# A change to a kernel

A Trainium2 kernel in raw Bass. Each change is traced through the code before it is run; then its result is given, and at the end why.

## The inputs

From the reference program:

~~~python
kernel_name = 'mk_adj_ffn_d4_adj_256_5ec9c3'
~~~

The reference program's inputs, by name, type and shape:

~~~text
x: float32 [1024, 256]
adj: int32 [1024, 1024]
L0_gnn_neigh: float32 [1024, 256]
L0_gnn_edge_emb: float32 [100000, 32]
L0_gnn_Wx1: float32 [256, 32]
L0_gnn_bx1: float32 [32]
L0_gnn_Wx2: float32 [32, 32]
L0_gnn_bx2: float32 [32]
L0_gnn_Wn1: float32 [256, 32]
L0_gnn_bn1: float32 [32]
L0_gnn_Wn2: float32 [32, 32]
L0_gnn_bn2: float32 [32]
L0_gnn_We: float32 [32, 32]
L0_gnn_be: float32 [32]
L0_gnn_Wv: float32 [256, 128]
L0_gnn_bv: float32 [128]
L0_gnn_Wfe: float32 [32, 128]
L0_gnn_bfe: float32 [128]
L0_gnn_Wfx: float32 [256, 128]
L0_gnn_bfx: float32 [128]
L0_ffn_gate_w: float32 [256, 16]
L0_ffn_gate_b: float32 [16]
L0_ffn_w1: float32 [16, 256, 512]
L0_ffn_b1: float32 [16, 512]
L0_ffn_w2: float32 [16, 512, 256]
L0_ffn_b2: float32 [16, 256]
L0_ffn_gamma: float32 [256]
L0_ffn_beta: float32 [256]
L1_gnn_W: float32 [256, 256]
L1_gnn_a_src: float32 [4, 64]
L1_gnn_a_dst: float32 [4, 64]
L1_ffn_gate_w: float32 [256, 8]
L1_ffn_gate_b: float32 [8]
L1_ffn_W1: float32 [8, 256, 512]
L1_ffn_b1: float32 [8, 512]
L1_ffn_W2: float32 [8, 512, 256]
L1_ffn_b2: float32 [8, 256]
L2_gnn_w1: float32 [256, 256]
L2_gnn_w2: float32 [256, 256]
L2_gnn_w3: float32 [256, 256]
L2_gnn_bias: float32 [256]
L2_ffn_Wr: float32 [256, 8]
L2_ffn_W1s: float32 [256, 1024]
L2_ffn_b1s: float32 [1024]
L2_ffn_W2s: float32 [1024, 256]
L2_ffn_b2s: float32 [256]
L2_ffn_W1p: float32 [8, 256, 1024]
L2_ffn_b1p: float32 [8, 1024]
L2_ffn_W2p: float32 [8, 1024, 256]
L2_ffn_b2p: float32 [8, 256]
L3_gnn_W: float32 [256, 256]
L3_gnn_a: float32 [512, 1]
L3_gnn_wtrans: float32 [512, 256]
L3_ffn_gate_w: float32 [256, 16]
L3_ffn_gate_b: float32 [16]
L3_ffn_w1: float32 [16, 256, 512]
L3_ffn_w2: float32 [16, 256, 512]
L3_ffn_w3: float32 [16, 512, 256]
~~~

## The kernel

This version passes the check below. Parts that the changes do not touch are left out, as marked.

~~~python
import concourse.bass as bass
from concourse import mybir
from contextlib import ExitStack
P = 128
N = 1024
NT = N // P
D = 256
DC = D // P
EPS = 1e-5
MASKED = -1e30
UN_NARROW, UN_WIDE = 4, 2
HEAD = 2
def build(nc, A, out):
# ... lines 14 to 25 left out
    with top:
        def keep(name, shape, dt=F32):
            return top.enter_context(nc.sbuf_tensor(name, shape, dt))
# ... lines 29 to 32 left out
        ident = keep("ident", [P, P])
# ... lines 34 to 46 left out
        more = keep("more", [1, 1], I32)
        table = keep("table", [P, 32 + UN_NARROW], U32)
        dest = keep("dest", [P, 32], U32)
        own = keep("own", [P, 32])
# ... lines 51 to 56 left out
        class Phase:
            def __init__(self, name, side="left"):
                self.name, self.side, self.ctx = name, side, ExitStack()
            def __enter__(self):
                return self
            def sb(self, name, shape, dt=F32):
                return self.ctx.enter_context(nc.sbuf_tensor(f"{self.name}_{name}", shape, dt, side=self.side))
            def ps(self, name, shape, dt=F32):
                return self.ctx.enter_context(nc.psum_tensor(f"{self.name}_{name}", shape, dt))
            def sem(self, name):
                sems.append(nc.alloc_semaphore(f"{self.name}_{name}"))
                return sems[-1]
# ... lines 69 to 116 left out
        class RowNorm:
            def __init__(self, ph, tp):
                self.tp = tp
                self.linked, self.raised = ph.sem("norm_linked"), ph.sem("norm_raised")
                self.var_ready, self.rstd_ready = ph.sem("norm_var"), ph.sem("norm_rstd")
                self.xn_ready, self.turned, self.xnT_ready = ph.sem("norm_xn"), ph.sem("norm_turned"), ph.sem("norm_xnT")
# ... lines 123 to 137 left out
            def turn(self, pe, t):
                n = len(self.tp)
                pe.wait_ge(self.xn_ready, t + 1)
                if t >= n:
                    pe.wait_ge(self.xnT_ready, t - n + 1)
                for c in range(DC):
                    ins = nc.tensor.transpose(self.tp[t % n][:, c, :], xn[:, t, c * P:(c + 1) * P], ident[:, :])
                ins.then_inc(self.turned, 1)
# ... lines 146 to 149 left out
        class Front(RowNorm):
            def __init__(self, ph, E, gw_name, gb_name, tp, psl, batches=None, raised_here=(NT - 1,)):
                super().__init__(ph, tp)
                self.raised_here, self.links = raised_here, 0
                self.batches = batches or [[t] for t in range(NT)]
                self.E, self.gw_name, self.gb_name = E, gw_name, gb_name
                self.psl = psl
                self.gw = ph.sb("front_gw", [P, DC, E])
                self.gb = ph.sb("front_gb", [P, E]) if gb_name else None
                self.loaded = ph.sem("front_loaded")
                self.summed, self.ranked, self.stored = ph.sem("front_summed"), ph.sem("front_ranked"), ph.sem("front_stored")
                self.ALL = 32 if gb_name else 16
            def load(self, sp):
                sp.dma_start(self.gw[:, :, :], A[self.gw_name].rearrange("(c p) n -> p c n", p=P)).then_inc(self.loaded, 16)
                if self.gb_name:
                    sp.dma_start(self.gb[:, :], A[self.gb_name].unsqueeze(0).to_broadcast([P, self.E]))\
                        .then_inc(self.loaded, 16)
# ... lines 167 to 222 left out
        class WeightedSum:
            def __init__(self, ph, room):
                K = 2
                self.K = K
                self.yg = [room[t % len(room)][:, t // len(room) * K * D:(t // len(room) + 1) * K * D]
                           .rearrange("p (k d) -> p k d", d=D) for t in range(NT)]
                self.loaded = [ph.sem(f"y_loaded{t}") for t in range(NT)]
                self.ready = ph.sem("sum_ready")
            def load(self, sp):
                y_v = y_rows[0:self.K * N, :].rearrange("(k t p) d -> p t k d", p=P, t=NT)
                for t in range(NT):
                    sp.dma_start(self.yg[t], y_v[:, t, :, :]).then_inc(self.loaded[t], 16)
            def add(self, dve, link, t, acc, base):
                dve.wait_ge(self.loaded[t], 16)
                link(nc.vector.scalar_tensor_tensor(out=acc, in0=self.yg[t][:, 0, :], scalar=wts[:, 0, t:t + 1],
                                                    in1=base, op0=ALU.mult, op1=ALU.add))
                nc.vector.scalar_tensor_tensor(out=acc, in0=self.yg[t][:, 1, :], scalar=wts[:, 1, t:t + 1],
                                               in1=acc, op0=ALU.mult, op1=ALU.add).then_inc(self.ready, 1)
        class LastLayer:
            base, arena = x, None
# ... lines 243 to 246 left out
            def sync(self, sp):
                o_v = out.rearrange("(t p) d -> p t d", p=P)
                for t in range(NT):
                    sp.wait_ge(self.sums.ready, t + 1)
# ... lines 251 to 264 left out
        class Handover:
            base, arena = x, None
# ... lines 267 to 272 left out
            def rows(self, dve, link):
                for t in range(NT + 1):
                    if t < NT:
                        self.sums.add(dve, link, t, x[:, t, :], x[:, t, :])
                        dve.wait_ge(self.sums.ready, t + 1)
# ... lines 278 to 283 left out
        def constants_gpsimd(pool, iota_i, iota_pi, made):
# ... lines 285 to 288 left out
            link(nc.gpsimd.affine_select(out=ident[:, :], in_=ident[:, :], compare_op=ALU.not_equal, fill=1.0,
                                         base=0, pattern=[[-1, P]], channel_multiplier=1))
            link(nc.gpsimd.memset(before_b[:, :], 1.0))
            link(nc.gpsimd.affine_select(out=before_b[:, :], in_=before_b[:, :], compare_op=ALU.is_gt, fill=0.0,
                                         base=0, pattern=[[1, P]], channel_multiplier=-1))
# ... lines 294 to 315 left out
        def attention(block, ph, heads, slope, lowest, rows, rest, values, width, finish,
# ... lines 317 to 321 left out
            pT = [ph.sb(f"pT{n}", [P, NT, P]) for n in range(2)]
            small = ph.sb("small", [P, 4, units])
            gm, bent, b1, b2 = (small[:, n, :] for n in range(4))
# ... lines 325 to 328 left out
            sloped, shifted, turned = ph.sem("sloped"), ph.sem("shifted"), ph.sem("turned")
# ... lines 330 to 335 left out
            def _(dve):
# ... lines 337 to 346 left out
                def shift(u):
                    dve.wait_ge(sloped, u + 1)
                    if u >= 2:
                        dve.wait_ge(turned, 2 * (u - 1))
# ... lines 351 to 371 left out
            def _(pool):
                link = linker(pool, pool_done)
                for u in range(units):
# ... lines 375 to 379 left out
                    nc.gpsimd.tensor_tensor(b2[:, c], b1[:, c], rest[:, c], ALU.subtract).then_inc(biased, 1)
# ... lines 381 to 385 left out
            def _(act):
# ... lines 387 to 392 left out
                def exp_of(u):
                    for hf in range(2):
                        act.wait_ge(turned, 2 * u + hf + 1)
# ... lines 396 to 418 left out
            def _(pe):
                if "tensor" in extra:
                    extra["tensor"](pe)
                def turn(u):
                    pe.wait_ge(shifted, u + 1)
                    for hf in range(2):
                        if u >= deep:
                            pe.wait_ge(exped, 2 * (u - deep) + hf + 1)
                        for c in range(hf * NT // 2, (hf + 1) * NT // 2):
                            ins = nc.tensor.transpose(tp[u % deep][:, c, :], lm[u % 2][:, c * P:(c + 1) * P],
                                                      ident[:, :])
                        ins.then_inc(turned, 1)
                def weigh(u):
                    k, part = divmod(u, group)
# ... lines 433 to 455 left out
        def attend(block, ph, front, heads, slope, lowest, rows, rest, values, width, finish, scores, done, free=0,
                   settle=None, more=(), group=1, behind=4, wait=0):
# ... lines 458 to 555 left out
        def graph0(gate_of):
            HID, OUT, ED = 32, 128, 32
            with Phase("g0") as ph:
# ... lines 559 to 564 left out
                with Phase("p0") as pp:
# ... lines 566 to 612 left out
                    def _(sp):
                        sp.dma_start(x[:, :, :], A["x"].rearrange("(t p) d -> p t d", p=P)).then_inc(x_loaded, 16)
# ... lines 615 to 619 left out
                        for t in range(NT):
                            sp.dma_start(adj[:, t, :], A["adj"][t * P:(t + 1) * P, :]).then_inc(adj_loaded[t], 16)
# ... lines 622 to 773 left out
        class BeforeGraph1(Handover):
            H, DH, SLOPE, EARLY = 4, 64, 0.2, 5
            base = xn
            def __init__(self, ph):
                H, DH = self.H, self.DH
                self.rest = ph.sb("rest", [P, NT, H])
                self.dst = ph.sb("dst", [P, H, N])
                self.V = ph.sb("V", [P, NT, H, DH + 1])
                self.w = ph.sb("w", [P, DC, D])
                self.wr = ph.sb("wr", [P, DC, D])
                self.a = ph.sb("a", [P, DC, 2])
                self.a_parted, self.parted = ph.sb("a_parted", [P, DC, 2, 2]), ph.sem("parted")
                self.wa = ph.sb("wa", [P, DC, H])
                self.wab = ph.sb("wab", [P, DC, H, P])
                self.weights_loaded, self.post_loaded = ph.sem("weights_loaded"), ph.sem("post_loaded")
                self.shifted = ph.sem("shifted")
                self.folded, self.spread = ph.sem("folded"), ph.sem("spread")
                self.columns, self.valued = ph.sem("columns"), ph.sem("valued")
                self.columns_kept, self.values_kept = ph.sem("columns_kept"), ph.sem("values_kept")
# ... lines 793 to 803 left out
            def prefetch(self, sp):
                sp.dma_start(self.w[:, :, :], A["L1_gnn_WT"].rearrange("(c p) n -> p c n", p=P)).then_inc(self.weights_loaded, 16)
                sp.dma_start(self.wr[:, :, :], A["L1_gnn_W"].rearrange("(c p) n -> p c n", p=P)).then_inc(self.weights_loaded, 16)
                sp.dma_start(self.a[:, :, :].rearrange("p c k -> p (c k)"), A["L1_gnn_aT"]).then_inc(self.weights_loaded, 16)
                for dst, name in ((self.gamma, "L0_ffn_gamma"), (self.beta, "L0_ffn_beta")):
                    sp.dma_start(dst[:, :], A[name].unsqueeze(0).to_broadcast([P, D])).then_inc(self.post_loaded, 16)
# ... lines 810 to 824 left out
            def tensor(self, pe):
# ... lines 826 to 834 left out
                pe.wait_ge(self.sums.ready, 1)
# ... lines 836 to 843 left out
            def project(self, pe, t):
                H = self.H
# ... lines 846 to 853 left out
                ins.then_inc(self.columns, 1)
# ... lines 855 to 868 left out
            def scalar(self, act):
                H, DH, SLOPE = self.H, self.DH, self.SLOPE
                nc.scalar.activation(spent[:, :], power[:, 0, :], ACT.Exp)
                def keep(t):
                    act.wait_ge(self.columns, t + 1)
                    nc.scalar.activation(self.dst[:, :, t * P:(t + 1) * P], self.pd[t % 2][:, :, :], ACT.Copy)\
                        .then_inc(self.columns_kept, 1)
                    act.wait_ge(self.valued, t + 1)
                    ins = nc.scalar.activation(self.rest[:, t, :], self.pv[t % 2][:, D:D + H], ACT.Copy, scale=1.0 - SLOPE)
                    if t < self.EARLY:
                        ins = self.keep_values(self.pv[t % 2][:, 0:D], t)
                    ins.then_inc(self.values_kept, 1)
# ... lines 881 to 885 left out
            def vector_idle(self, dve):
                H, DH = self.H, self.DH
# ... lines 888 to 890 left out
                for k in range(2):
                    part = slice(k * DH, (k + 1) * DH)
# ... lines 893 to 895 left out
            def vector(self, dve):
# ... lines 897 to 901 left out
                def summed(t):
                    z = self.z[:, t, :]
                    self.sums.add(dve, link, t, z, xn[:, t, 0:D])
                    dve.wait_ge(self.sums.ready, t + 1)
# ... lines 906 to 930 left out
        def graph1(before, gate_of):
            H, DH, SLOPE = before.H, before.DH, before.SLOPE
            rest, dst, V = before.rest, before.dst, before.V
            with Phase("g1") as ph:
                r, part = ph.sb("r", [P, NT, H, 1]), [ph.sb(f"part{n}", [P, H, DH]) for n in range(2)]
# ... lines 936 to 955 left out
                attend(block, ph, front, H, SLOPE, lambda u: False, lambda u: dst[:, u % H, :],
                          rest[:, :, :].rearrange("p t h -> p (t h)"),
                          lambda u, c: V[:, c, u % H, :], DH + 1, finish, None, lambda t: (t + 1) * H + 4,
                       more={"tensor": project, "scalar_first": place}, group=H, behind=5, wait=2)
        class BeforeGraph2(Handover):
            KINDS, AHEAD = 3, 1
            def __init__(self, ph):
                KINDS, size = self.KINDS, NT * self.KINDS * D
                self.arena = ph.sb("arena", [P, size], F32R)[:, :]
                self.high = ph.sb("high", [P, NT, KINDS, D], F32R)
                self.low = self.arena.rearrange("p (t v d) -> p t v d", t=NT, v=KINDS)
                self.w, self.bias = ph.sb("w", [P, DC, KINDS, D]), ph.sb("bias", [P, D])
                self.adjT = [ph.sb(f"adjT{n}", [P, NT, P], I32) for n in range(2)]
                self.mask = [ph.sb(f"mask{n}", [P, KINDS, NT, P], F32R) for n in range(2)]
                self.pso = [ph.ps(f"pso{n}", [P, D]) for n in range(2)]
                self.loaded, self.masked = ph.sem("loaded"), ph.sem("masked")
                self.adjT_loaded = [ph.sem(f"adjT_loaded{n}") for n in range(2)]
                self.multiplied, self.rounded, self.split = ph.sem("multiplied"), ph.sem("rounded"), ph.sem("split")
# ... lines 974 to 977 left out
            def prefetch(self, sp):
                for v in range(self.KINDS):
                    sp.dma_start(self.w[:, :, v, :], A[f"L2_gnn_w{v + 1}"].rearrange("(c p) n -> p c n", p=P))\
                        .then_inc(self.loaded, 16)
                sp.dma_start(self.bias[:, :], A["L2_gnn_bias"].unsqueeze(0).to_broadcast([P, D])).then_inc(self.loaded, 16)
# ... lines 983 to 1001 left out
            def tensor(self, pe):
                pe.wait_ge(self.loaded, 16 * (self.KINDS + 1))
# ... lines 1004 to 1025 left out
            def scalar(self, act):
                for t in range(NT + 1):
                    if t < NT:
                        self.norm.place(act, t)
                    if t >= 1:
                        act.wait_ge(self.multiplied, t)
                        pair, last = self.psh[(t - 1) % 2]
                        nc.scalar.activation(self.high[:, t - 1, 0:2, :], pair, ACT.Copy)
                        nc.scalar.activation(self.high[:, t - 1, 2:3, :], last, ACT.Copy).then_inc(self.rounded, 1)
# ... lines 1035 to 1038 left out
            def vector(self, dve):
                link = linker(dve, self.linked)
                def lower(t):
                    dve.wait_ge(self.rounded, t + 1)
                    pair, last = self.psh[t % 2]
# ... lines 1044 to 1046 left out
                for t in range(NT + 3):
                    if 1 <= t <= NT:
                        self.norm.norm(dve, t - 1)
                    if t < NT:
                        self.sums.add(dve, link, t, x[:, t, :], x[:, t, :])
                        dve.wait_ge(self.sums.ready, t + 1)
# ... lines 1053 to 1055 left out
        def graph2(before, gate_of, own_weights):
            first = before.AHEAD
            with Phase("g2") as ph:
# ... lines 1059 to 1061 left out
                masked, summed, added, biased = ph.sem("masked"), ph.sem("summed"), ph.sem("added"), ph.sem("biased")
                vd, own_loaded = ph.sem("vd"), ph.sem("own_loaded")
# ... lines 1064 to 1066 left out
                def _(sp):
                    for t in range(2, NT):
# ... lines 1069 to 1071 left out
                        if t == 3:
                            front.load(sp)
                            for buf, src in own_weights:
                                sp.dma_start(buf, src).then_inc(own_loaded, 16)
                    front.store(sp)
                @block.tensor
                def _(pe):
                    for t in range(NT):
                        if t >= 2:
                            pe.wait_ge(masked, t - 1)
                            pe.wait_ge(added, t - 1)
                        if t >= first:
                            for c in range(NT):
                                ins = before.product(t, c)
                            ins.then_inc(summed, 1)
# ... lines 1087 to 1102 left out
                def _(dve):
# ... lines 1104 to 1107 left out
                    for t in range(NT):
                        if t >= 1 and t + 1 < NT:
                            dve.wait_ge(adjT_loaded[(t + 1) % 2], 16 * ((t + 1) // 2))
                            if t > first:
                                dve.wait_ge(summed, t - first)
# ... lines 1113 to 1117 left out
                        if t >= first:
                            dve.wait_ge(summed, t + 1 - first)
                        nc.vector.tensor_tensor(x[:, t, :], x[:, t, :], before.pso[t % 2][:, :], ALU.add).then_inc(added, 1)
                        dve.wait_ge(added, t + 1)
# ... lines 1122 to 1127 left out
        class BeforeGraph3(Handover):
            EARLY = NT // 2
            def __init__(self, ph, room):
                self.V = room
                self.projected, self.placed = ph.sem("projected"), ph.sem("placed")
                self.rest = ph.sb("rest", [P, NT, 2])
                self.dst = ph.sb("dst", [P, 2, N])
                self.wt = ph.sb("wt", [P, DC, 2, D])
                self.wT = ph.sb("wT", [P, DC, D])
                self.a = ph.sb("a", [P, 2, DC])
                self.wa = ph.sb("wa", [P, DC, 2])
                self.wab = ph.sb("wab", [P, DC, P])
                self.weights_loaded, self.wt_loaded = ph.sem("weights_loaded"), ph.sem("wt_loaded")
                self.folded, self.spread = ph.sem("folded"), ph.sem("spread")
                self.columns, self.owns, self.kept = ph.sem("columns"), ph.sem("owns"), ph.sem("dst_kept")
# ... lines 1143 to 1148 left out
            def prefetch(self, sp):
                sp.dma_start(self.wT[:, :, :], A["L3_gnn_WT"].rearrange("(f p) d -> p f d", p=P)).then_inc(self.weights_loaded, 16)
                sp.dma_start(self.a[:, :, :].rearrange("p k f -> p (k f)"), A["L3_gnn_aT"]).then_inc(self.weights_loaded, 16)
# ... lines 1152 to 1156 left out
            def tensor(self, pe):
# ... lines 1158 to 1166 left out
                for t in range(NT + 1):
                    if t < NT:
                        self.norm.turn(pe, t)
                    if t >= 1:
# ... lines 1171 to 1175 left out
                        if t % (NT // 2) == 0:
                            ins.then_inc(self.columns, 1)
# ... lines 1178 to 1210 left out
            def keep(self, act, hf):
                act.wait_ge(self.columns, hf + 1)
                ps, q = self.half(hf)
                nc.scalar.activation(self.dst[:, 0, q], ps, ACT.Copy).then_inc(self.kept, 1)
            def vector(self, dve):
# ... lines 1216 to 1225 left out
                for hf in range(2):
                    dve.wait_ge(self.kept, hf + 1)
# ... lines 1228 to 1233 left out
        def graph3(before, gate_of):
            SLOPE = 0.2
            rest, dst, V = before.rest, before.dst, before.V
            with Phase("g3") as ph:
# ... lines 1238 to 1282 left out
                attend(block, ph, front, 2, SLOPE, lambda u: u % 2 == 1, lambda u: dst[:, u % 2, :],
# ... lines 1284 to 1286 left out
                       more={"tensor": project, "scalar_early": place, "scalar_step": scalar_step,
                             "scalar_end": lambda act: exp_step(NT - 1, act), "vector_step": vector_step,
                             "vector_end": lambda dve, link: elu(NT - 1, dve, link)})
        def gate(ph, L, E, all_probs, un, function, spare, room, dense):
# ... lines 1291 to 1295 left out
            both = ph.sb("both", [P, NT + 1, E], BF16)
            filled, tiles = ph.sb("filled", [P, E], U32), ph.sb("tiles", [P, E], U32)
            base = ph.sb("base", [P, E])
# ... lines 1299 to 1326 left out
            tiles_known, rows_known, turns_known = ph.sem("tiles_known"), ph.sem("rows_known"), ph.sem("turns_known")
# ... lines 1328 to 1356 left out
            def scalar_column(act):
                act.wait_ge(on_tiles, 1)
                nc.scalar.activation(token[:, :, 1, :], on_tile[:, :, :], ACT.Copy, scale=iota_p[:, :]).then_inc(weighted, 1)
                nc.scalar.activation(spent[:, :], power[:, 0, :], function)
            links = []
            def vector_onehots(dve):
# ... lines 1363 to 1372 left out
            def vector_slots(dve):
# ... lines 1374 to 1383 left out
                nc.vector.tensor_scalar(more[:, :], turns[0:1, :], float(-HEAD), None, ALU.add).then_inc(turns_known, 1)
# ... lines 1385 to 1395 left out
            def vector_tiles(dve):
# ... lines 1397 to 1402 left out
            def vector_columns(dve):
                link = links[0]
# ... lines 1405 to 1415 left out
            def vector_rows(dve):
                link = links[0]
# ... lines 1418 to 1421 left out
                nc.vector.tensor_scalar(table[:, 0:R], row[:, :], N - 1, None, ALU.bitwise_and).then_inc(rows_known, 1)
            def vector_experts(dve):
                link = links[0]
                link(nc.vector.tensor_reduce(et[:, :], past[:, :, :], AX.X, ALU.add))
                nc.vector.tensor_scalar(etab[0:1, 0:R], et[:, :], float(E - 1), None, ALU.min).then_inc(tiles_known, 1)
            def vector_dest(dve):
                link = linker(dve, ph.sem("dest_linked"))
                link(nc.vector.scalar_tensor_tensor(out=none[:, :], in0=row[:, :], scalar=0.0, in1=own[:, 0:R],
# ... lines 1430 to 1435 stand in the diff
                else:
                    link(nc.vector.tensor_scalar(den[:, 1, :], den[:, 0, :], 1.0, None, ALU.add))
                link(nc.vector.reciprocal(wts[:, 0, :], den[:, 1, :]))
                link(nc.vector.tensor_tensor(wts[:, 1, :], den[:, 0, :], wts[:, 0, :], ALU.mult))
                if dense:
                    for k in range(2):
                        ins = nc.vector.tensor_tensor(nth[:, k, :, :], oh[:, k, :, :], bc(wts[:, k, :].unsqueeze(2), [P, NT, E]),
                                                      ALU.mult)
                    link(ins)
# ... lines 1445 to 1451 stand in the diff
                self.E, self.name, self.pT = E, name, pT
                self.rows, self.turned_rows = ph.sb("dense", [P, NT, E]), ph.sb("denseT", [E, N])
                self.b2 = ph.sb("b2", [E, D])
                self.ready, self.turned, self.kept = ph.sem("dense_ready"), ph.sem("dense_turned"), ph.sem("dense_kept")
                self.loaded, self.summed, self.added = ph.sem("b2_loaded"), ph.sem("bias_summed"), ph.sem("bias_added")
            def load(self, sp):
                sp.dma_start(self.b2[:, :], A[self.name][0:self.E, :]).then_inc(self.loaded, 16)
            def turn(self, pe, n):
                if n >= 2:
                    pe.wait_ge(self.kept, n - 1)
                for part in range(DC):
                    ins = nc.tensor.transpose(self.pT[n % 2][0:self.E, part, :], self.rows[:, n * DC + part, :], ident[:, :])
                ins.then_inc(self.turned, 1)
            def keep(self, act):
                for n in range(NT // DC):
                    act.wait_ge(self.turned, n + 1)
                    nc.scalar.activation(self.turned_rows[:, n * DC * P:(n + 1) * DC * P].rearrange("e (c q) -> e c q", c=DC),
                                         self.pT[n % 2][0:self.E, :, :], ACT.Copy).then_inc(self.kept, 1)
            def sum(self, pe):
                pe.wait_ge(self.loaded, 16)
                pe.wait_ge(self.kept, NT // DC)
                for t in range(NT):
                    if t >= 2:
                        pe.wait_ge(self.added, t - 1)
                    nc.tensor.matmul(self.pT[t % 2][:, :, :].rearrange("p c q -> p (c q)"), self.turned_rows[:, t * P:(t + 1) * P],
                                     self.b2[:, :], start=True, stop=True).then_inc(self.summed, 1)
                pe.wait_ge(self.added, NT)
            def add(self, dve, target):
                for t in range(NT):
# ... lines 1481 to 1486 stand in the diff
                self.h_hi, self.h_lo, self.w2_hi, self.w2_lo, self.ys = h_hi, h_lo, w2_hi, w2_lo, ys
                self.loaded = loaded
                self.risen, self.ready, self.rounded = ph.sem("own_risen"), ph.sem("own_ready"), ph.sem("own_rounded")
                self.split, self.fallen, self.kept = ph.sem("own_split"), ph.sem("own_fallen"), ph.sem("own_kept")
                self.w_rounded, self.w_split = ph.sem("own_w_rounded"), ph.sem("own_w_split")
            def rise(self, pe, k):
                F = self.FC * P
                if k == 0:
                    pe.wait_ge(self.loaded, 48)
                if k >= 2:
                    pe.wait_ge(self.ready, k - 1)
                for f in range(self.FC):
                    for c in range(DC):
                        ins = nc.tensor.matmul(self.pH[k % 2][:, f, :], w1_own[:, c * F + f * P:c * F + (f + 1) * P],
                                               xnT[:, c, k * P:(k + 1) * P], start=(c == 0), stop=(c == DC - 1))
                ins.then_inc(self.risen, 1)
            def fall(self, pe, k):
                pe.wait_ge(self.w_split, 1)
                pe.wait_ge(self.split, k + 1)
                if k >= 2:
                    pe.wait_ge(self.kept, k - 1)
                m = k % 2
                for f in range(self.FC):
                    for n, (h, w) in enumerate(((self.h_hi, self.w2_hi), (self.h_hi, self.w2_lo), (self.h_lo, self.w2_hi))):
                        ins = nc.tensor.matmul(self.pY[m][:, :], h[m][:, f, :], w[:, f * D:(f + 1) * D],
                                               start=(f == 0 and n == 0), stop=(f == self.FC - 1 and n == 2))
                ins.then_inc(self.fallen, 1)
            def clear(self, pe, b):
                if b == 1:
                    pe.wait_ge(self.ready, NT)
            def round_weights(self, act):
                act.wait_ge(self.loaded, 48)
                nc.scalar.activation(self.w2_hi[:, :], w2_own[:, :], ACT.Copy).then_inc(self.w_rounded, 1)
            def activate(self, act, k):
# ... lines 1521 to 1528 left out
                ins.then_inc(self.ready, 1)
                act.wait_ge(self.ready, k + 1)
                nc.scalar.activation(self.h_hi[m][:, :, :], self.hT[m], ACT.Copy).then_inc(self.rounded, 1)
# ... lines 1532 to 1540 left out
            def end(self, dve, k):
                m = k % 2
                dve.wait_ge(self.fallen, k + 1)
                nc.vector.tensor_tensor(self.ys[m][:, :], self.pY[m][:, :], b2_own[:, :], ALU.add).then_inc(self.kept, 1)
                dve.wait_ge(self.kept, k + 1)
                nc.vector.tensor_tensor(x[:, k, :], x[:, k, :], self.ys[m][:, :], ALU.add)
        def experts(L, E, F, kind, all_probs, own_loaded, w1_name, w2_name, b2_name, after):
            UN = un = UN_WIDE if own_loaded else UN_NARROW
            T = loop_tiles(E, UN)
            FC = F // P
            up = 2 if kind == "silu" else 1
            function = {"relu": ACT.Relu, "gelu": ACT.Gelu, "silu": ACT.Silu}[kind]
            W1C = up * DC * F + (0 if kind == "silu" else FC)
            LEAST = 2 * N // P // UN
            LAG = UN + (2 if own_loaded else 1)
            with Phase(f"r{L}") as pr, Phase(f"e{L}") as ph:
                pT = [pr.ps(f"pT{n}", [P, DC, P]) for n in range(2)]
# ... lines 1558 to 1566 stand in the diff
                ys = [ph.sb(f"ys{n}", [P, D]) for n in range(UN)]
                idx = [ph.sb(f"idx{n}", [P, 1], U32) for n in range(UN)]
                if after.arena is None:
                    h_hi, h_lo = ([ph.sb(f"{k}{n}", [P, FC, P], F32R) for n in range(2)] for k in ("h_hi", "h_lo"))
                    w2_hi, w2_lo = ([ph.sb(f"{k}{n}", [P, FC * D], F32R) for n in range(2)] for k in ("w2_hi", "w2_lo"))
                else:
                    W2C, HC = FC * D, FC * P
                    w2_hi, w2_lo = ([after.arena[:, n * W2C:(n + 1) * W2C] for n in (2 * k, 2 * k + 1)] for k in range(2))
                    h_hi, h_lo = ([after.arena[:, 4 * W2C + n * HC:4 * W2C + (n + 1) * HC].rearrange("p (f q) -> p f q", q=P)
# ... lines 1576 to 1578 left out
                if own_loaded:
# ... lines 1580 to 1590 left out
                turned, xsT_ready = ph.sem("turned"), ph.sem("xsT_ready")
# ... lines 1592 to 1594 left out
                after.attach(ph, sums, pT, pY, pH)
                block = ph.block()
                w1_v, w2_v = A[w1_name], A[w2_name]
                def loop(eng, step):
                    eng.wait_ge(turns_known, 1)
                    further = eng.value_load(more[0:1, 0:1], min_val=LEAST - HEAD, max_val=T // UN - HEAD)
# ... lines 1601 to 1608 left out
                own = OwnTiles(ph, FC, function, pH, pY, hT, h_hi, h_lo, w2_hi[1], w2_lo[1], ys, own_loaded) if own_loaded else None
                def before(i, b, by):
                    return i + (b - by) // UN, (b - by) % UN
                def early(i, b, n):
                    return isinstance(i, int) and UN * i + b < n
                @block.sync
# ... lines 1615 to 1626 stand in the diff
                    def step(i, b):
                        t = UN * i + b
                        e = sp.value_load(etab[0:1, bass.ds(t, 1)], min_val=0, max_val=E - 1)
                        if early(i, b, UN):
                            sp.wait_ge(w1_loaded[b], 16)
# ... lines 1632 to 1647 left out
                    sums.load(sp)
                    after.sync(sp)
                @block.gpsimd
                def _(pool):
# ... lines 1652 to 1658 left out
                    def load(i, b):
                        t = UN * i + b
                        if not early(i, b, UN):
                            pool.wait_ge(turned, t - UN + 1)
                        pool.wait_ge(idx_ready, t + 1)
                        pool.nop(nofuse=True)
                        pool.indirect_dma_start(out=xs[b][:, :], out_offset=None, in_=xn_rows[:, :],
                                                in_offset=bass.IndirectOffsetOnAxis(ap=idx[b][:, :], axis=0))\
                            .then_inc(xs_loaded[b], 16)
                    def step(i, b):
                        load(i, b)
# ... lines 1670 to 1676 left out
                    after.gpsimd(pool)
                @block.tensor
                def _(pe):
                    def turn(i, b):
                        t = UN * i + b
                        pe.wait_ge(xs_loaded[b], 16 * (i + 1))
                        if not early(i, b, 2):
                            pe.wait_ge(xsT_ready, t - 1)
                        for c in range(DC):
                            ins = nc.tensor.transpose(pT[b % 2][:, c, :], xs[b][:, c * P:(c + 1) * P], ident[:, :])
                        ins.then_inc(turned, 1)
                    def rise(i, b):
                        t = UN * i + b
                        pe.wait_ge(w1_loaded[b], 16 * (i + 2))
# ... lines 1691 to 1696 stand in the diff
                                ins = nc.tensor.matmul(pH[b % 2][:, f, :], w1[b][:, at:at + P], xsT[b % 2][:, c, :],
                                                       start=(c == 0), stop=(c == DC - 1))
                        ins.then_inc(h_summed, 1)
                    def fall(i, b):
                        t = UN * i + b
                        pe.wait_ge(w2_split, t + 1)
                        pe.wait_ge(h_split, t + 1)
                        if own and early(i, b, UN):
                            pe.wait_ge(own.kept, NT - 1 + b)
# ... lines 1706 to 1708 left out
                        for f in range(FC):
                            for n, (h, w) in enumerate(((h_hi, w2_hi), (h_hi, w2_lo), (h_lo, w2_hi))):
                                ins = nc.tensor.matmul(pY[m][:, :], h[m][:, f, :], w[m][:, f * D:(f + 1) * D],
                                                       start=(f == 0 and n == 0), stop=(f == FC - 1 and n == 2))
                        ins.then_inc(y_summed, 1)
                    def step(i, b):
                        second = early(i, b, 2) and not early(i, b, 1) and not own
                        if second:
                            rise(*before(i, b, 1))
                        turn(i, b)
                        if own and early(i, b, UN):
                            own.clear(pe, b)
                        if not early(i, b, 1) and not second:
                            rise(*before(i, b, 1))
                        if own and early(i, b, 2) and b == 1:
                            own.fall(pe, NT - 1)
# ... lines 1725 to 1727 left out
                    if own:
                        for k in range(NT):
                            own.rise(pe, k)
                            if k == 0:
                                ranks(pe)
                            if k > 0:
                                own.fall(pe, k - 1)
                            if k == 4:
                                table_of_pairs(pe)
# ... lines 1737 to 1754 stand in the diff
                @block.scalar
                def _(act):
                    def step(i, b):
                        t = UN * i + b
                        act.wait_ge(w2_loaded[b], 16 * (i + 2))
                        if own and early(i, b, UN):
                            act.wait_ge(own.fallen, NT - 1 + b)
                            act.wait_ge(own.split, NT - 1 + b)
                        if not early(i, b, 2):
                            act.wait_ge(y_summed, t - 1)
                        nc.scalar.activation(w2_hi[b % 2][:, :], w2[b][:, :], ACT.Copy).then_inc(w2_rounded, 1)
                        act.wait_ge(h_summed, t + 1)
                        if kind == "silu":
                            if not early(i, b, 2):
                                act.wait_ge(h_ready, t - 1)
                            nc.scalar.activation(sg[b % 2][:, :, :], pH[b % 2][:, 0:FC, :], function)\
                                .then_inc(h_gated, 1)
                        else:
                            if not early(i, b, 2):
                                act.wait_ge(h_split, t - 1)
                            for f in range(FC):
                                b1 = w1[b][:, DC * F + f:DC * F + f + 1]
                                ins = nc.scalar.activation(hT[b % 2][:, f, :], pH[b % 2][:, f, :],
                                                           function, bias=b1)
                            ins.then_inc(h_ready, 1)
                        act.wait_ge(h_ready, t + 1)
                        nc.scalar.activation(h_hi[b % 2][:, :, :], hT[b % 2], ACT.Copy).then_inc(h_rounded, 1)
                    exps, slots, column = gate_scalar
                    exps(act)
                    if own:
                        own.round_weights(act)
                        for k in range(NT):
                            own.activate(act, k)
                            if k == 1:
                                slots(act)
                            if k == 2:
                                column(act)
# ... lines 1792 to 1799 stand in the diff
                def _(dve):
                    def copy(i, b):
                        t = UN * i + b
                        dve.wait_ge(turned, t + 1)
                        if not early(i, b, 2):
                            dve.wait_ge(h_summed, t - 1)
                        nc.vector.tensor_copy(xsT[b % 2][:, :, :], pT[b % 2][:, :, :]).then_inc(xsT_ready, 1)
# ... lines 1807 to 1809 left out
                    def product(i, b):
# ... lines 1811 to 1814 left out
                        nc.vector.tensor_tensor(hT[b % 2], sg[b % 2][:, :, :], pH[b % 2][:, FC:2 * FC, :],
# ... lines 1816 to 1824 left out
                    def end(i, b):
# ... lines 1826 to 1830 left out
                        nc.vector.tensor_copy(ys[b][:, :], pY[b % 2][:, :]).then_inc(y_ready, 1)
                    def step(i, b):
# ... lines 1833 to 1838 left out
                        if own and early(i, b, 2) and b == 1:
                            own.end(dve, NT - 1)
                        if not early(i, b, 2):
                            end(*before(i, b, 2))
                    def first_rows(dve):
# ... lines 1844 to 1862 stand in the diff
                        product(last, UN - 1)
                    split_h(last, UN - 1)
# ... lines 1865 to 1871 stand in the diff
            experts(L, E, F, kind, all_probs, own_loaded, f"w1_{L}", f"w2_{L}", f"b2_{L}" if b2 else None, after)
        def layer_end():
            nc.clear_and_free_semaphores(sems)
            sems.clear()
# ... lines 1876 to 1884 left out
        ffn(1, 8, 512, "gelu", before2, all_probs=True)
        layer_end()
        with Phase("own") as po:
# ... lines 1888 to 1890 left out
            own_weights = [(w1_own[:, :], A["w1_2"][8, :, :]), (w2_own[:, :], A["w2_2"][8, :, :]),
                           (b2_own[:, :], A["b2_2"][8, :].unsqueeze(0).to_broadcast([P, D]))]
            own_loaded = graph2(before2, (8, "L2_ffn_Wr", None), own_weights)
# ... lines 1894 to 1901 left out
def _arrays(inputs):
# ... lines 1903 to 1905 left out
    def rows(w):
# ... lines 1907 to 1932 left out
def kernel(**inputs):
# ... lines 1934 to 1938 left out
    A = {n: nc.dram_tensor(n + "_in", v.shape, mybir.dt.from_np(v.dtype), kind="ExternalInput").ap()
# ... lines 1940 to 1944 left out
~~~

## The check

Each version is built for the chip and then run in the instruction-level simulator with its race detector on. The run must end, and the outputs must be finite and agree with the reference within bounds. A version can fail by a data race, a semaphore race, a deadlock, NaN or inf, wrong values, a read of memory that it has not written, or a refusal by the build. The simulator fills memory that was never written with NaN and refuses most reads of bytes that still belong to an earlier tile.

## Change 1, to the kernel above

~~~diff
--- before.py
+++ after.py
@@ -1430,6 +1430,8 @@
                                                     op0=ALU.is_equal, op1=ALU.mult))
                 nc.vector.scalar_tensor_tensor(out=dest[:, 0:R], in0=row[:, :], scalar=-float(CODE * P), in1=none[:, :],
                                                op0=ALU.add, op1=ALU.add)
+            def vector_weights(dve):
+                link = links[0]
                 dve.wait_ge(exped, 1)
                 if all_probs:
                     link(nc.vector.tensor_reduce(den[:, 1, :], ez[:, :, :], AX.X, ALU.add))
@@ -1445,7 +1447,8 @@
                     nc.vector.tensor_tensor(dense.rows[:, :, :], nth[:, 0, :, :], nth[:, 1, :, :], ALU.add)\
                         .then_inc(dense.ready, 1)
             return ((tensor_ranks, tensor_table), (scalar_exps, scalar_slots, scalar_column),
-                    (vector_onehots, vector_slots, vector_tiles, vector_columns, vector_rows, vector_experts, vector_dest),
+                    (vector_onehots, vector_slots, vector_tiles, vector_columns, vector_weights, vector_rows, vector_experts,
+                     vector_dest),
                     tiles_known, rows_known, turns_known)
         class SecondBiases:
             def __init__(self, ph, E, name, pT):
@@ -1481,6 +1484,49 @@
                     dve.wait_ge(self.summed, t + 1)
                     nc.vector.tensor_tensor(target[:, t, 0:D], target[:, t, 0:D],
                                             self.pT[t % 2][:, :, :].rearrange("p c q -> p (c q)"), ALU.add).then_inc(self.added, 1)
+        class GapBiases:
+            def __init__(self, ph, E, name, pT, pY, pH):
+                self.E, self.name = E, name
+                self.pT = [t[:, :, :].rearrange("p c q -> p (c q)") for t in pT] + [t[:, :] for t in pY]
+                self.pS = [h[:, :, :].rearrange("p f q -> p (f q)").rearrange("p (t d) -> p t d", d=D) for h in pH]
+                self.rows, self.turned_rows = ph.sb("dense", [P, NT, E]), ph.sb("denseT", [E, N])
+                self.b2 = ph.sb("b2", [E, D])
+                self.ready, self.turned, self.kept = ph.sem("dense_ready"), ph.sem("dense_turned"), ph.sem("dense_kept")
+                self.loaded, self.summed, self.added = ph.sem("b2_loaded"), ph.sem("bias_summed"), ph.sem("bias_added")
+            def load(self, sp):
+                sp.dma_start(self.b2[:, :], A[self.name][0:self.E, :]).then_inc(self.loaded, 16)
+            def turn(self, pe):
+                pe.wait_ge(self.ready, 1)
+                for n in range(NT // DC):
+                    for part in range(DC):
+                        ins = nc.tensor.transpose(self.pT[n][0:self.E, part * P:(part + 1) * P], self.rows[:, n * DC + part, :],
+                                                  ident[:, :])
+                    ins.then_inc(self.turned, 1)
+            def keep(self, act):
+                for n in range(NT // DC):
+                    act.wait_ge(self.turned, n + 1)
+                    nc.scalar.activation(self.turned_rows[:, n * DC * P:(n + 1) * DC * P], self.pT[n][0:self.E, :], ACT.Copy)\
+                        .then_inc(self.kept, 1)
+            def sum(self, pe, rows_known):
+                pe.wait_ge(self.loaded, 16)
+                for pair in range(NT // 2):
+                    pe.wait_ge(self.kept, pair + 1 if pair < NT // 2 - 1 else NT // DC)
+                    if pair == 1:
+                        pe.wait_ge(rows_known, 1)
+                    if pair >= 2:
+                        pe.wait_ge(self.added, pair - 1)
+                    for t in (2 * pair, 2 * pair + 1):
+                        ins = nc.tensor.matmul(self.pS[pair % 2][:, t % 2, :], self.turned_rows[:, t * P:(t + 1) * P],
+                                               self.b2[:, :], start=True, stop=True)
+                    ins.then_inc(self.summed, 1)
+            def clear(self, pe, b):
+                pe.wait_ge(self.added, NT // 2 - 1 + b)
+            def add(self, dve, target):
+                for pair in range(NT // 2):
+                    dve.wait_ge(self.summed, pair + 1)
+                    two = slice(2 * pair, 2 * pair + 2)
+                    nc.vector.tensor_tensor(target[:, two, 0:D], target[:, two, 0:D], self.pS[pair % 2][:, :, :], ALU.add)\
+                        .then_inc(self.added, 1)
         class OwnTiles:
             def __init__(self, ph, FC, function, pH, pY, hT, h_hi, h_lo, w2_hi, w2_lo, ys, loaded):
                 self.FC, self.function, self.pH, self.pY, self.hT = FC, function, pH, pY, hT
@@ -1558,9 +1604,10 @@
                 pY = [pr.ps(f"pY{n}", [P, D]) for n in range(2)]
                 pH = [pr.ps(f"pH{n}", [P, up * FC, P]) for n in range(2)]
                 room = [h[:, :, :].rearrange("p f q -> p (f q)") for h in (pT if own_loaded else pH)]
-                biases = SecondBiases(pr, E, b2_name, pT) if b2_name else None
+                gap = b2_name and not own_loaded
+                biases = GapBiases(pr, E, b2_name, pT, pY, pH) if gap else SecondBiases(pr, E, b2_name, pT) if b2_name else None
                 gate_tensor, gate_scalar, gate_vector, tiles_known, rows_known, turns_known = \
-                    gate(pr, L, E, all_probs, un, function, None if own_loaded else pY[1][:, 0:P], room, biases)
+                    gate(pr, L, E, all_probs, un, function, None if own_loaded or gap else pY[1][:, 0:P], room, biases)
                 w1 = [ph.sb(f"w1{n}", [P, W1C]) for n in range(UN)]
                 w2 = [ph.sb(f"w2{n}", [P, FC * D]) for n in range(UN)]
                 xs = [ph.sb(f"xs{n}", [P, D]) for n in range(UN)]
@@ -1615,12 +1662,14 @@
                 def _(sp):
                     def guess(b):
                         return b * E // UN
+                    if gap:
+                        biases.load(sp)
                     for b in range(UN):
                         if kind == "silu" and b == UN - 1:
                             sp.wait_ge(xs_loaded[0], 16)
                         sp.dma_start(w1[b][:, :], w1_v[guess(b), :, :]).then_inc(w1_loaded[b], 16)
                         sp.dma_start(w2[b][:, :], w2_v[guess(b), :, :]).then_inc(w2_loaded[b], 16)
-                    if biases:
+                    if biases and not gap:
                         biases.load(sp)
                     after.prefetch(sp)
                     sp.wait_ge(tiles_known, 1)
@@ -1691,6 +1740,8 @@
                         pe.wait_ge(xsT_ready, t + 1)
                         if not early(i, b, 2):
                             pe.wait_ge(h_ready, t - 1)
+                        elif gap:
+                            biases.clear(pe, b)
                         for f in range(up * FC):
                             for c in range(DC):
                                 at = (f // FC * DC + c) * F + f % FC * P
@@ -1737,18 +1788,21 @@
                     else:
                         ranks(pe)
                         table_of_pairs(pe)
+                        if gap:
+                            biases.turn(pe)
+                            biases.sum(pe, rows_known)
                     last = loop(pe, step)
-                    if biases:
+                    if own:
                         pe.wait_ge(biases.ready, 1)
                         biases.turn(pe, 0)
                     rise(last, UN - 1)
-                    if biases:
+                    if own:
                         biases.turn(pe, 1)
                     fall(last, UN - 2)
-                    if biases:
+                    if own:
                         biases.turn(pe, 2)
                     fall(last, UN - 1)
-                    if biases:
+                    if own:
                         biases.turn(pe, 3)
                         biases.sum(pe)
                     after.tensor(pe)
@@ -1792,8 +1846,10 @@
                     else:
                         slots(act)
                         column(act)
+                        if gap:
+                            biases.keep(act)
                     loop(act, step)
-                    if biases:
+                    if own:
                         biases.keep(act)
                     after.scalar(act)
                 @block.vector
@@ -1844,19 +1900,21 @@
                         dve.wait_ge(rows_known, 1)
                         for b in range(UN):
                             next_rows(b, b)
-                    onehots, slots, tiles, columns, rows, experts_known, destinations = gate_vector
+                    onehots, slots, tiles, columns, weights, rows, experts_known, destinations = gate_vector
                     onehots(dve)
                     if own:
                         for k in range(NT):
                             for part in {0: [slots, own.split_weights], 1: [tiles], 2: [columns, experts_known],
-                                         5: [rows, first_rows, destinations]}.get(k, []):
+                                         5: [rows, first_rows, destinations, weights]}.get(k, []):
                                 part(dve)
                             own.split_hidden(dve, k)
                             if k > 0:
                                 own.end(dve, k - 1)
                     else:
-                        for part in (slots, tiles, columns, rows, first_rows, experts_known, destinations):
+                        for part in (slots, tiles, columns, weights, rows, first_rows, experts_known, destinations):
                             part(dve)
+                        if biases:
+                            biases.add(dve, after.base)
                     last = loop(dve, step)
                     split_w2(last, UN - 1)
                     if kind == "silu":
@@ -1865,7 +1923,7 @@
                     end(last, UN - 2)
                     end(last, UN - 1)
                     after.vector_idle(dve)
-                    if biases:
+                    if own:
                         biases.add(dve, after.base)
                     after.vector(dve)
         def ffn(L, E, F, kind, after, b2=True, all_probs=False, own_loaded=None):
~~~

### Trace

1. The diff, in order.
 - `vector_weights` is split out of `vector_dest` and uses `links[0]` in place of the `dest_linked` linker. It touches `den`, `wts`, `nth` and `dense.rows`. The returned tuple gains it before `vector_rows`.
 - `GapBiases` is new. It transposes into pT0, pT1, pY0 and pY1, sums in pairs into pH0 and pH1, and uses `turned`, `kept`, `summed` and `added`.
 - `gap` selects it where `b2_name` is given without `own_loaded`. The gate's `spare` becomes None there instead of `pY[1][:, 0:P]`.
 - SP loads b2 first for `gap`.
 - `rise` gains `biases.clear(pe, b)` for early tiles.
 - PE, ACT and DVE run the gap biases before their loops, and the tail bias work is kept for `own` only.

2. Weights split. Does `link = links[0]` exist when it runs? `vector_columns` already opens with the same `link = links[0]` and runs before `weights` in both orders. In the own layer, slot 5 is `[rows, first_rows, destinations, weights]`, so the old order holds there. In the other layers `weights` now precedes `rows`. The printed inputs are `exped`, `ez`, `den` and `oh`; `exped` comes from `exps(act)`, first on ACT. `nth` is overwritten when `dense` is set. The printed ends of `rows`, `experts` and `dest` use `row`, `past`, `et`, `own` and `none`, not `nth`. Lines 1418 to 1421 are left out, so a read of `nth` there cannot be excluded, but none is shown.

3. `turn`. PE runs `ranks`, `table_of_pairs`, then `pe.wait_ge(self.ready, 1)`. Can this be a cycle? DVE reaches `dense.ready` after slots, tiles, columns and weights, which need ranks from PE (already issued) and exps from ACT. ACT enters `keep` only after `column`, whose `on_tiles` wait precedes any bias work. Nothing on that path waits for `turned`. It closes.
 For n = 0..3, two transposes of `rows[:, 2n+part, :]`, [128, E], go to `[0:E, part*P:(part+1)*P]` of a 1 KiB tile, and `turned` reaches n+1. Source and identity are SBUF fp32 and the output is PSUM, which suits TensorE.

4. Does n = 3 overwrite gate data in pY1? The old `spare` was `pY[1][:, 0:P]`. The changed argument `None if own_loaded or gap` takes the gate off that tile. pT belongs to the gate only in the own layer, since `room` is still pH for gap. So the four targets are not gate rooms.

5. What None costs in PSUM. The body of `gate` that handles None is left out. If it allocates a tile, the printed ones are pT 2, pY 2 and pH 2. In layer 1 `before2` holds two `pso` tiles besides. At a bank each that is eight, and a ninth would not fit the 8 banks that the Trainium skill's PSUM page gives. By bytes the sum with FC = 4 is 2 + 2 + 4 + 2 = 10 KiB of 16. Whether tiles are padded to banks, and what None selects, is not printed. This remains an open risk for the build, not a finding.

6. `keep`: ACT waits `turned >= n+1`, then copies [0:E, 256] to columns 256n to 256n+255 of `turned_rows`, and `kept` becomes n+1. Tiles 2n and 2n+1 occupy exactly those columns, so pair p needs `kept >= p+1`, which `sum` waits for: 1, 2, 3, and 4 for the last.

7. `sum`. With F = 512, FC = 4 and pH is [128, 4, 128], so pS is [128, 2, 256], one 2 KiB bank, and `t % 2` indexes 0 and 1. Layer 1 prints F = 512; layer 0's call is left out. Pair 0 uses pH0, pair 1 pH1, pair 2 pH0 after `added >= 1`, pair 3 pH1 after `added >= 2`. Two groups share a bank, both with `start=True`. Does the second clear the first? The Trainium skill's PSUM page says the bits are cleared, not the data, and each group here is a single matmul to disjoint columns. Nothing accumulates later, so both values stand.

8. The gate's rooms. Pair 0 writes pH0 with no `rows_known` wait; pair 1 writes pH1 after `pe.wait_ge(rows_known, 1)`. Is pH0 still being read by the gate? PE got here through `dense.ready`, which DVE raises after slots, tiles, columns and weights. Which room each table occupies is left out. If pH0 is read only through those parts it is covered; the distinct wait for pH1 fits a second room read by `rows`.
 The wait itself cannot hang: DVE issues `rows` before `biases.add`.

9. DVE `add`: waits `summed` at 1, 2, 3, 4 and adds [128, 2, 256] from one PSUM input and one SBUF input. That is within the one-PSUM-input rule. PE at pair 2 needs `added` 1, which follows `summed` 1 already issued, so PE and DVE alternate without a cycle. `first_rows` and destinations come before `add` and, as printed, wait only on `rows_known` and the `dest_linked` linker.

10. Handover to the loop. `turn(0,0)` writes pT0; ACT's last read of it is covered by `kept >= 4` before pair 3, and the same wait covers pY for `fall`. `rise(0,0)` writes pH0 after `added >= 4 - 1 + 0 = 3`, which is pair 2's read. `rise(0,1)` writes pH1 after `added >= 4`, pair 3's read. For tile 2, `early(i, b, 2)` is false and the older `h_ready` branch holds. `clear` sits in the `elif`, reached only with integer i, so no register enters it.

11. Target rows. `base` is `xn` for BeforeGraph1 and `x` elsewhere. The add now precedes the expert loop. Experts gather from `xn_rows` in DRAM, so changed SBUF values do not reach them. Could the store of xn to `xn_rows` still be reading SBUF? It was issued in the previous graph's block; `Front.store`'s completion wait is left out. Later `sums.add` reads the base on DVE. The VectorE page of the Trainium skill warns that same-engine order alone is unsafe, but PE passes `added >= 4` before `rise(0,1)`, and DVE later waits on results of that, so the read is ordered.

12. Removed tail blocks. `if biases` becomes `if own` at each PE, ACT and DVE place, so no tail wait is left without its increments. The old final `pe.wait_ge(self.added, NT)` is for the own class still. For gap, `after.tensor` may reuse pT, pY and pH after fully ordered early reads. SP's b2 load comes earlier, into a buffer of the same phase, with `loaded >= 16` before use. For a layer without b2, `gap` is falsy, `biases` is None and nothing runs.

13. Forecast. The synchronisation of the new early bias work closes wherever printed. The riskiest new access is PE's reuse of pH0 and pH1, closed by `pe.wait_ge(self.added, NT // 2 - 1 + b)` and `rows_known`. What remains open is the PSUM room behind `spare` None, which would fail first as a build refusal, and then the unseen use of pH0 by the gate. Passing is the likelier result.

Verdict before the run: it passes the check (chance of passing: 66 in 100).

### Result

The version failed with a data race.

~~~text
PsumBankConflict: PSUM bank conflict (core 0): PE WRITE(r1_pY0) and the earlier DVE READ(r1_pY0) both use PSUM bank 4, partitions 0-31, and nothing orders them: the earlier instruction is DVE instruction #805 and engine PE is only synchronized with DVE instructions through #803.
Prior Instruction I-7177 : DVE TensorCopy out=[dt.float32@e1_ys2_set:[[256, 128], [1, 256]]] in=[dt.float32@r1_pY0_set:[[256, 128], [1, 256]]]  update:S[e1_y_ready]++1
Current Instruction I-6426 :  PE Matmult wait:S[n2_loaded]>=64 out=[dt.float32@r1_pY0_set:[[256, 128], [1, 128]]] in=[dt.bfloat16@ones_b_set:[[128, 128], [1, 128]], dt.bfloat16@ones_b_set:[[128, 128], [1, 128]]] start_tensor_calc=True stop_tensor_calc=True tile_size=(128, 128) tile_position=(0, 0) 
~~~

## Trying a fix

In layer 1, PE writes `r1_pY0` under `S[n2_loaded]>=64`. That is 16 * (3 + 1), the wait that opens `BeforeGraph2.tensor`. DVE instruction #805 still reads the bank: its output `e1_ys2` and UN = 4 make it `end(last, UN - 2)`. PE is synchronized with DVE only through #803. Formerly every biased layer ran `biases.sum(pe)` here. Its `pe.wait_ge(self.added, NT)` counted adds that DVE made after both final `end` calls. The tail's change from `if biases` to `if own` removed that order for `gap`, and `fall(last, UN - 1)` shows none for these copies. PE needs both copies finished, `ys[3]` from pY1 included. `y_ready` counts one per tile, so UN * last + UN covers them. One wait before `after.tensor(pe)` serves every `gap` layer, keeping the early sums.

~~~diff
--- before.py
+++ after.py
@@ -1806,4 +1806,6 @@
                         biases.turn(pe, 3)
                         biases.sum(pe)
+                    elif gap:
+                        pe.wait_ge(y_ready, UN * last + UN)
                     after.tensor(pe)
                 @block.scalar
~~~

The full `y_ready` count follows the last reads of pY0 and pY1, so the next PE write is ordered. DVE's `end` calls need `y_summed` from falls already issued, so no cycle shows. The register expression equals t + 1 in the final `fall`, a form already used. The left-out part of `end` and unseen work in `after` could hide another fault, perhaps another order that the tail biases supplied. Passing is likely. Chance of passing: 84 in 100.

The patched version passed the check.

The run confirms that a PE wait for the last `y_ready` count removes the reported conflict and that it ends without deadlock; the patched version was not run on a chip. It cures the fault. It gives up any overlap of the start of `after.tensor(pe)` with the last two `end` copies. Only pY0 was reported, so the need to wait for pY1's copy is not proven. The printed code shows no other place to mend.

## Why change 1 failed

The rule that decides the case comes from the Trainium skill's PSUM page: two engines on one bank and quadrant need ordering. Before the change, the tail wait on `added` supplied it, because the adds that it counted stood behind the last reads in DVE's queue.

That page measures PE writes against VectorE reads raising `PSUM_COLLISION` with wrong data, so on hardware the same could follow if the two overlap.

The trace in hindsight. Step 12 went wrong. Its remark that "no tail wait is left without its increments" is true, but its claim that `after.tensor` "may reuse pT, pY and pH after fully ordered early reads" is false. It looked only at the early bias reads and not at the loop's last reads of pY by `end`. It named `pe.wait_ge(self.added, NT)` and dismissed it as belonging to the own class, without asking what that wait had protected in layer 1.

The write of pY0 stands in lines left out and is known from the message. The printed lines show why it needed care: `end` copies `pY[b % 2]`, `after.attach(ph, sums, pT, pY, pH)` hands over the same tiles, and the `loaded` wait printed in `after.tensor` is a DMA wait.

Step 13's worry about the PSUM room behind `spare` None did not fail the build: the patched version keeps that argument. Step 13 also named the reuse of pH0 and pH1 as the riskiest new access and took passing for likelier; the fault was on pY0, after the loop. Step 11's claim that PE's wait on `added` orders the later `sums.add` was not contradicted: the patched version passes with those lines unchanged.

To carry over. When a block is moved from the end of a phase to an earlier place, list the waits it held on each engine and check which later reuse of a buffer, in PSUM or SBUF, leaned on them, the last tiles' reads on another engine included.
